# A change to a kernel

A Trainium2 kernel in raw Bass. Each change is traced through the code before it is run; then its result is given, and at the end why.

## The inputs

The reference program's inputs, by name, type and shape:

~~~text
L0_attn_x: float32 [1, 2048, 128]
L0_attn_in_proj_w: float32 [772, 128]
L0_attn_conv_w: float32 [512, 4]
L0_attn_conv_b: float32 [512]
L0_attn_dt_bias: float32 [4]
L0_attn_A_log: float32 [4]
L0_attn_D: float32 [4]
L0_attn_norm_w: float32 [256]
L0_attn_out_proj_w: float32 [128, 256]
L0_attn_ln_w: float32 [128]
L0_attn_ln_b: float32 [128]
L0_ffn_wqkv: float32 [2, 128, 1536]
L0_ffn_q_scale: float32 [2, 64]
L0_ffn_k_scale: float32 [2, 64]
L0_ffn_wo: float32 [2, 512, 128]
L0_ffn_ln_g: float32 [2, 128]
L0_ffn_ln_b: float32 [2, 128]
L0_ffn_w1: float32 [2, 128, 682]
L0_ffn_b1: float32 [2, 682]
L0_ffn_w2: float32 [2, 341, 128]
L0_ffn_b2: float32 [2, 128]
L1_attn_w_down_q: float32 [64, 128]
L1_attn_w_down_kv: float32 [64, 128]
L1_attn_w_up_q: float32 [1024, 64]
L1_attn_w_up_k: float32 [1024, 64]
L1_attn_w_up_v: float32 [1024, 64]
L1_attn_w_out: float32 [128, 1024]
L1_attn_ln_scale: float32 [128]
L1_attn_ln_bias: float32 [128]
L1_ffn_input_ids: int32 [2, 64]
L1_ffn_gate_w: float32 [16, 128]
L1_ffn_gate_b: float32 [16]
L1_ffn_w13: float32 [16, 128, 128]
L1_ffn_w2: float32 [16, 128, 64]
L1_ffn_w13_s: float32 [128, 128]
L1_ffn_w2_s: float32 [128, 64]
~~~

## The kernel

This version passes the check below. Parts that the changes do not touch are left out, as marked.

~~~python
import concourse.bass as bass
from concourse import mybir
from concourse.alu_op_type import AluOpType as ALU
from contextlib import ExitStack
import numpy as np
F32 = mybir.dt.float32
F32R = mybir.dt.float32r
BF16 = mybir.dt.bfloat16
ACT = mybir.ActivationFunctionType
AX = mybir.AxisListType
P = 128
D = 128
S = 2048
T = S // P
CH = 512
NC = S // CH
EPS = 1e-5
class Chain:
    def __init__(self, eng, sem):
        self.eng, self.sem, self.n = eng, sem, 0
    def __call__(self, ins):
        self.n += 1
        ins.then_inc(self.sem, 1)
        self.eng.wait_ge(self.sem, self.n)
class Space:
# ... lines 26 to 33 left out
    def sb(self, name, shape, dt=F32):
        return self.stack.enter_context(self.nc.sbuf_tensor(f"{self.name}.{name}", shape, dt))
    def ps(self, name, shape, dt=F32):
        return self.stack.enter_context(self.nc.psum_tensor(f"{self.name}_{name}", shape, dt))
    def sem(self, name):
        holder = self.nc.semaphore(f"{self.name}_{name}")
        sem = holder.__enter__()
        Space.used.append((holder, sem))
        return sem
def clear_semaphores(nc):
    with nc.Block() as block:
        @block.gpsimd
        def _(pool):
            for _, sem in Space.used:
                pool.sem_clear(sem)
    while Space.used:
        Space.used.pop()[0].__exit__(None, None, None)
def normalise(nc, name, src, dst, scale=None, shift=None, residual=None):
    with Space(nc, name) as sp:
        stats = sp.sb("stats", [P, T, 6])
        moments = sp.sb("moments", [P, T, 2])
        spread = sp.sb("spread", [P, T])
        eps = sp.sb("eps", [P, 1])
        order, var_ready, std_ready = sp.sem("order"), sp.sem("var"), sp.sem("std")
        scaled, eps_ready, shifted = sp.sem("scaled"), sp.sem("eps_ready"), sp.sem("shifted")
        with nc.Block() as block:
            @block.vector
            def _(dve):
                nc.vector.memset(eps[:], EPS).then_inc(eps_ready, 1)
                for t in range(T):
                    nc.vector.bn_stats(stats[:, t], src[:, t]).then_inc(order, 1)
                for t in range(T):
                    dve.wait_ge(order, t + 1)
# ... lines 67 to 69 left out
                link = Chain(dve, order)
# ... lines 71 to 77 left out
                else:
                    for t in range(T):
                        nc.vector.scalar_tensor_tensor(out=dst[:, t], in0=src[:, t], scalar=moments[:, t, 0:1],
                                                       in1=scale, op0=ALU.subtract, op1=ALU.mult).then_inc(scaled, 1)
# ... lines 82 to 86 left out
            if scale is not None:
                @block.gpsimd
                def _(pool):
                    nc.gpsimd.tensor_tensor(residual[:], residual[:], shift.unsqueeze(1).broadcast_to([P, T, D]),
                                            ALU.add).then_inc(shifted, 1)
            @block.scalar
            def _(act):
                act.wait_ge(eps_ready, 1)
                act.wait_ge(var_ready, 1)
                nc.scalar.activation(spread[:], moments[:, :, 1], ACT.Sqrt,
                                     bias=eps[:, 0:1]).then_inc(std_ready, 1)
HEADS_S, HEAD_S, STATE = 4, 64, 128
INNER = HEADS_S * HEAD_S
TAPS = 4
def state_space(nc, dram, const, x_tok, out_tok):
    ident, upto, after, ones = const["ident"], const["upto"], const["after"], const["ones"]
    HP = HEADS_S * P
    with Space(nc, "ss") as sp:
        w_xbc = sp.sb("w_xbc", [P, 4 * P])
        w_zdt = sp.sb("w_zdt", [P, INNER + HEADS_S])
        conv_w = sp.sb("conv_w", [P, 4, TAPS])
        conv_b = sp.sb("conv_b", [P, 4])
        rows = sp.sb("rows", [P, 3 * HEADS_S + 2 * D])
        norm_w = sp.sb("norm_w", [P, 2])
        w_out = sp.sb("w_out", [P, 2, D])
        xbc = sp.sb("xbc", [P, 4, S])
        gate = sp.sb("gate", [P, T, INNER])
        dt = sp.sb("dt", [P, T, HEADS_S])
        decay = sp.sb("decay", [P, T, HEADS_S])
# ... lines 116 to 122 stand in the diff
            proj = sa.ps("proj", [P, 4, CH])
            zdt = sa.ps("zdt", [P, 2, CH])
            turn_done, xT_ready, pads = sa.sem("turn_done"), sa.sem("xT_ready"), sa.sem("pads")
            proj_done, raw_ready, conv_done = sa.sem("proj_done"), sa.sem("raw_ready"), sa.sem("conv_done")
            zdt_done, z_read, order = sa.sem("zdt_done"), sa.sem("z_read"), sa.sem("order")
            with nc.Block() as block:
                @block.sync
                def _(sync):
                    for dst, src in ((w_xbc, "w_xbc"), (w_zdt, "w_zdt"), (conv_w, "conv_w"), (conv_b, "conv_b"),
                                     (rows, "ss_rows"), (norm_w, "norm_w"), (w_out, "w_out_s")):
                        sync.dma_start(dst[:], dram[src]).then_inc(w_loaded, 16)
                @block.gpsimd
                def _(pool):
                    nc.gpsimd.memset(raw[:, :, 0:TAPS - 1], 0.0).then_inc(pads, 1)
                @block.tensor
                def _(pe):
                    pe.wait_ge(const["x_loaded"], 16)
                    pe.wait_ge(const["loaded"], const["count"])
                    for g in range(NC):
                        if g >= 2:
                            pe.wait_ge(xT_ready, g - 1)
                        for k in range(4):
                            ins = nc.tensor.transpose(turned[:, g % 2, k * P:(k + 1) * P], x_tok[:, 4 * g + k],
# ... lines 146 to 158 stand in the diff
                            if n >= 4:
# ... lines 160 to 165 stand in the diff
                        act.wait_ge(turn_done, g + 1)
                        nc.scalar.activation(xT[:, g * CH:(g + 1) * CH], turned[:, g % 2], ACT.Copy)\
                            .then_inc(xT_ready, 1)
# ... lines 169 to 180 stand in the diff
                            n = ct * NC + c
# ... lines 182 to 262 stand in the diff
            return ap.unsqueeze(2).broadcast_to([P, HEADS_S, width])
        with Space(nc, "ssc") as sc:
            xb = sc.sb("xb", [P, 2, 3 * P])
            steps = sc.sb("steps", [P, 2, HP])
            fade = sc.sb("fade", [P, 2, HP])
            gram = sc.sb("gram", [P, 2, P])
            mix = sc.sb("mix", [P, 2, HP])
            x_dt = sc.sb("x_dt", [P, 2, INNER])
            x_st = sc.sb("x_st", [P, 2, INNER])
            x_sk = sc.sb("x_sk", [P, 2, INNER])
            state = sc.sb("state", [P, 2, INNER])
            y = sc.sb("y", [P, INNER])
            turned = sc.ps("turned", [P, 2, CH])
            between = sc.ps("between", [P, 2, CH])
            y_ps = sc.ps("y_ps", [P, 2, CH])
# ... lines 278 to 284 stand in the diff
                @block.tensor
                def _(pe):
                    def front(c):
                        cols = slice(c * P, (c + 1) * P)
                        if c >= 2:
                            pe.wait_ge(m["xb_ready"], c - 1)
                            pe.wait_ge(m["fade_ready"], c - 1)
                        for k in range(3):
                            nc.tensor.transpose(turned[:, c % 2, k * P:(k + 1) * P], xbc[:, k, cols], ident[:])
# ... lines 294 to 297 left out
                        nc.tensor.matmul(between[:, c % 2], after[:], steps[:, c % 2], start=True, stop=True)\
                            .then_inc(m["front"], 1)
                    front(0)
                    for c in range(T):
# ... lines 302 to 305 left out
                        if c >= 2:
                            pe.wait_ge(m["y_read"], c - 1)
                        for h in range(HEADS_S):
                            nc.tensor.matmul(y_ps[:, c % 2, h * HEAD_S:(h + 1) * HEAD_S],
                                             mix[:, c % 2, h * P:(h + 1) * P],
                                             x_dt[:, c % 2, h * HEAD_S:(h + 1) * HEAD_S], start=True, stop=True)
                        pe.wait_ge(m["state_ready"], c + 1)
                        nc.tensor.matmul(y_ps[:, c % 2, INNER:], xbc[:, 3, c * P:(c + 1) * P], state[:, c % 2],
                                         start=True, stop=True).then_inc(m["y_done"], 1)
                        nc.tensor.matmul(st_ps[:, 0:INNER], xb[:, c % 2, INNER:], x_st[:, c % 2],
                                         start=True, stop=True).then_inc(m["st_done"], 1)
                @block.gpsimd
                def _(pool):
                    def steps_of(c):
                        if c >= 2:
                            pool.wait_ge(m["front"], c - 1)
                        nc.gpsimd.tensor_tensor(steps[:, c % 2].rearrange(h4, h=HEADS_S),
                                                upto[:].unsqueeze(1).broadcast_to([P, HEADS_S, P]),
                                                per_head(decay[:, c], P), ALU.mult).then_inc(m["steps_ready"], 1)
                    nc.gpsimd.memset(state[:, 0], 0.0).then_inc(m["state_ready"], 1)
                    steps_of(0)
                    for c in range(T):
                        if c + 1 < T:
                            steps_of(c + 1)
                        pool.wait_ge(m["xb_ready"], c + 1)
                        if c >= 2:
                            pool.wait_ge(m["st_done"], c - 1)
                            pool.wait_ge(m["gated"], c - 1)
                        x = xb[:, c % 2, 0:INNER].rearrange(h4, h=HEADS_S)
                        for dst, by in ((x_dt, dt[:, c]), (x_sk, skip), (x_st, dt_after[:, c])):
                            ins = nc.gpsimd.tensor_tensor(dst[:, c % 2].rearrange(h4, h=HEADS_S), x, per_head(by),
                                                          ALU.mult)
# ... lines 338 to 343 stand in the diff
                            act.wait_ge(m["st_done"], c - 1)
                            act.wait_ge(m["x_ready"], c - 1)
                        nc.scalar.activation(xb[:, c % 2], turned[:, c % 2, 0:3 * P], ACT.Copy)\
                            .then_inc(m["xb_ready"], 1)
# ... lines 348 to 353 stand in the diff
                    def mixes(c):
                        dve.wait_ge(m["front"], c + 1)
                        nc.vector.tensor_tensor(gram[:, c % 2], gs_ps[:, 0:P], upto[:], ALU.mult)\
                            .then_inc(m["gram_ready"], 1)
                        dve.wait_ge(m["gram_ready"], c + 1)
                        dve.wait_ge(m["fade_ready"], c + 1)
                        if c >= 2:
                            dve.wait_ge(m["y_done"], c - 1)
                        nc.vector.tensor_tensor(mix[:, c % 2].rearrange(h4, h=HEADS_S),
                                                fade[:, c % 2].rearrange(h4, h=HEADS_S),
                                                gram[:, c % 2].unsqueeze(1).broadcast_to([P, HEADS_S, P]), ALU.mult)\
                            .then_inc(m["mix_ready"], 1)
                    mixes(0)
# ... lines 367 to 381 stand in the diff
                                                     y_ps[:, c % 2, INNER:].rearrange(h4, h=HEADS_S),
                                                     per_head(grow_upto[:, c]), ALU.mult))
                        nc.vector.tensor_tensor(y[:], y[:], y_ps[:, c % 2, 0:INNER], ALU.add).then_inc(m["y_read"], 1)
                        dve.wait_ge(m["y_read"], c + 1)
# ... lines 386 to 400 stand in the diff
                    def turn(t):
                        if t >= 2:
                            pe.wait_ge(m["yT_ready"], t - 1)
                        for k in range(2):
                            ins = nc.tensor.transpose(turned[:, t % 2, k * P:(k + 1) * P], gate[:, t, k * P:(k + 1) * P],
                                                      ident[:])
                        ins.then_inc(m["turn_done"], 1)
                    turn(0)
                    for t in range(T):
# ... lines 410 to 433 stand in the diff
                        nc.scalar.activation(yT[:, t % 2], turned[:, t % 2, 0:INNER], ACT.Copy)\
                            .then_inc(m["yT_ready"], 1)
# ... lines 436 to 447 stand in the diff
    normalise(nc, "n0", out_tok, out_tok)
    clear_semaphores(nc)
DEPTH = 2
HEADS_L, HEAD_L, WINDOW = 8, 64, 64
INNER_L = HEADS_L * HEAD_L
PAIRS = HEADS_L // 2
KEYS = WINDOW + P
HIDDEN = 341
# ... lines 456 to 461 left out
def attention_layer(nc, dram, const, tables, layer, src, dst):
    with Space(nc, f"la{layer}") as sp:
# ... lines 464 to 470 left out
def project_qkv(nc, dram, const, tables, layer, src, wo, qkT, v, inverse):
    ident, plain_turns, wqkv, rows = const["ident"], tables["turns"], tables["wqkv"], tables["rows"]
    LAG = 3
    SLOTS = LAG + 1
    QK = 2 * INNER_L
    with Space(nc, f"lp{layer}") as s:
# ... lines 477 to 479 left out
        square = s.sb("square", [P, 2, QK])
        rotated = s.sb("rotated", [P, SLOTS, QK])
        crossed = s.sb("crossed", [P, 2, QK])
        turned = s.ps("turned", [P, 2, CH])
        qk_ps = s.ps("qk_ps", [P, 2, 2, CH])
        v_ps = s.ps("v_ps", [P, 2, CH])
        m = {n: s.sem(n) for n in ("turn_done", "low_ready", "high_ready", "zeroed", "qk_done", "v_done", "v_read",
# ... lines 487 to 497 left out
        with nc.Block() as block:
            @block.sync
            def _(sync):
                sync.dma_start(wo[:], dram[f"wo{layer}"]).then_inc(m["wo_loaded"], 16)
                sync.wait_ge(m["wo_loaded"], 16)
            @block.tensor
            def _(pe):
# ... lines 505 to 511 left out
                def project(t):
                    h = hT[:, t * P:(t + 1) * P]
                    pe.wait_ge(m["low_ready"], t // 4 + 1)
                    pe.wait_ge(m["high_ready"], t // 4 + 1)
                    if t >= 2:
                        pe.wait_ge(m["square_ready"], t - 1)
                        pe.wait_ge(m["sin_done"], t - 1)
                    for k in range(2):
                        ins = nc.tensor.matmul(qk_ps[:, t % 2, k], h, wqkv[:, cols(k)], start=True, stop=True)
                    ins.then_inc(m["qk_done"], 1)
                    if t >= 2:
                        pe.wait_ge(m["v_read"], t - 1)
                    nc.tensor.matmul(v_ps[:, t % 2], h, wqkv[:, cols(2)], start=True, stop=True)\
                        .then_inc(m["v_done"], 1)
# ... lines 526 to 549 left out
            def _(act):
                def take_low(g):
                    act.wait_ge(m["turn_done"], g + 1)
                    nc.scalar.activation(hT[0:64, cols(g)], turned[0:64, g % 2], ACT.Copy).then_inc(m["low_ready"], 1)
# ... lines 554 to 559 left out
                def root(t):
                    act.wait_ge(m["clipped"], t + 1)
                    nc.scalar.activation(inverse[:, t], inverse[:, t], ACT.Sqrt).then_inc(m["root_ready"], 1)
                def take_v(t):
                    act.wait_ge(m["v_done"], t + 1)
                    nc.scalar.activation(v[:, t], v_ps[:, t % 2], ACT.Copy).then_inc(m["v_read"], 1)
# ... lines 566 to 585 left out
            def _(dve):
# ... lines 587 to 592 left out
                def cosines(t):
# ... lines 594 to 597 left out
                    nc.vector.tensor_tensor(by_head(rotated[:, t % SLOTS]), heads_of(t), angles(t, 0, 0, HEAD_L),
                                            ALU.mult).then_inc(m["cos_done"], 1)
# ... lines 600 to 608 left out
                def norms(t):
                    dve.wait_ge(m["square_ready"], t + 1)
                    nc.vector.tensor_reduce(inverse[:, t], square[:, t % 2].rearrange("p (h d) -> p h d", d=HEAD_L), AX.X,
                                            ALU.add).then_inc(m["summed"], 1)
# ... lines 613 to 632 left out
            def _(pool):
# ... lines 634 to 636 left out
                for g in range(NC):
                    tiles = slice(4 * g, 4 * g + 4)
                    nc.gpsimd.tensor_tensor(turns[:, tiles], plain_turns[:, tiles], by_angle, ALU.mult)\
                        .then_inc(m["turns_ready"], 1)
                def add(t):
# ... lines 642 to 644 left out
                    nc.gpsimd.tensor_tensor(both, both, crossed[:, t % 2], ALU.add).then_inc(m["added"], 1)
                def scale_keys(t):
# ... lines 647 to 649 left out
                    nc.gpsimd.tensor_tensor(keys, keys, inverse[:, t, HEADS_L:].unsqueeze(2)
                                            .broadcast_to([P, HEADS_L, HEAD_L]), ALU.mult).then_inc(m["scaled"], 1)
# ... lines 652 to 656 left out
def attend_local(nc, const, layer, band, qkT, v, inverse, wo, src, dst):
    ident = const["ident"]
    HH = HEADS_L // 2
    U = 2 * T
    W = 2 * P
    SLOTS = 3
    with Space(nc, f"lt{layer}") as s:
        probs = s.sb("probs", [P, SLOTS, HH, W])
        before = s.sb("before", [P, 2, HH * P])
        own = s.sb("own", [P, 2, HH * P])
        most = s.sb("most", [P, 2, HH])
        bias = s.sb("bias", [P, 2, HH])
        total = s.sb("total", [P, SLOTS, HH])
# ... lines 670 to 673 left out
        prod = s.ps("prod", [P, CH])
        names = ["zeroed", "sim_done", "max_ready", "bias_ready", "exp_done", "recip_ready", "probs_ready",
                 "turn_done", "own_ready", "before_ready", "o_done", "oT_ready", "prod_done", "added"]
        m = {n: s.sem(n) for n in names}
        def first_key(u):
            return WINDOW if u < 2 else 0
        with nc.Block() as block:
# ... lines 681 to 747 left out
            def _(pool):
                nc.gpsimd.memset(probs[:, :, :, 0:P], 0.0).then_inc(m["zeroed"], 1)
                for u in range(U):
                    slot = u % SLOTS
                    pool.wait_ge(m["recip_ready"], u + 1)
                    p = probs[:, slot, :, WINDOW:]
                    nc.gpsimd.tensor_tensor(p, p, total[:, slot].unsqueeze(2).broadcast_to([P, HH, KEYS]),
                                            ALU.mult).then_inc(m["probs_ready"], 1)
            @block.scalar
            def _(act):
                act.wait_ge(m["zeroed"], 1)
                def exps(u):
# ... lines 760 to 764 left out
                    for b in range(2):
                        for k in range(2):
                            slot = 2 * b + k
                            head = half * HH + 2 * k + b
                            ins = nc.scalar.activation(probs[:, u % SLOTS, slot, WINDOW + lo:],
                                                       sim[:, u % 2, b, k * KEYS + lo:(k + 1) * KEYS], ACT.Exp,
                                                       scale=inverse[:, t, head:head + 1],
                                                       bias=bias[:, u % 2, slot:slot + 1],
                                                       accum_out=total[:, u % SLOTS, slot:slot + 1])
# ... lines 774 to 785 left out
            def _(dve):
                def biases(u):
# ... lines 788 to 794 left out
                    nc.vector.scalar_tensor_tensor(out=bias[:, u % 2].rearrange("p (b k) -> p b k", b=2),
# ... lines 796 to 798 left out
                                                   op0=ALU.mult, op1=ALU.mult).then_inc(m["bias_ready"], 1)
                def invert(u):
                    dve.wait_ge(m["exp_done"], u + 1)
                    nc.vector.reciprocal(total[:, u % SLOTS], total[:, u % SLOTS]).then_inc(m["recip_ready"], 1)
# ... lines 803 to 811 left out
                for u in range(U + 3):
# ... lines 813 to 818 left out
                    if u >= 4 and u % 2 == 0:
                        t = (u - 4) // 2
                        dve.wait_ge(m["prod_done"], t + 1)
                        nc.vector.tensor_tensor(dst[:, t], prod[:, 0:D], src[:, t], ALU.add).then_inc(m["added"], 1)
def feed_forward(nc, dram, const, tables, layer, x):
# ... lines 824 to 826 left out
    with Space(nc, f"ff{layer}") as sp:
# ... lines 828 to 836 left out
        stats = sp.sb("stats", [P, T, 6])
        moments = sp.sb("moments", [P, T, 2])
        spread = sp.sb("spread", [P, T])
        eps = sp.sb("eps", [P, 1])
        warm = sp.sb("warm", [P, 1])
        loaded = sp.sem("loaded")
        with Space(nc, f"fp{layer}") as s:
            turned = s.ps("turned", [P, 2, CH])
            a_ps = s.ps("a_ps", [P, 2, CH])
            g_ps = s.ps("g_ps", [P, 2, CH])
            prod = s.ps("prod", [P, 2, CH])
            m = {n: s.sem(n) for n in ("turn_done", "hT_ready", "a_done", "g_done", "gelu_ready", "hidden_ready",
# ... lines 849 to 854 left out
            with nc.Block() as block:
                @block.sync
                def _(sync):
                    for d, n in ((norm, "ffn_norm"), (w1, "w1"), (b1, "b1"), (w2, "w2"), (b2, "b2")):
                        sync.dma_start(d[:], dram[f"{n}{layer}"]).then_inc(loaded, 16)
                    if layer + 1 < DEPTH:
                        load_projection(sync, dram, tables, layer + 1)
                @block.gpsimd
                def _(pool):
                    for g in range(NC):
                        tiles = slice(4 * g, 4 * g + 4)
                        nc.gpsimd.tensor_copy(h[:, tiles, 0:HALF], x[:, tiles, 0:HALF]).then_inc(m["half_ready"], 1)
                    pool.wait_ge(loaded, 5 * 16)
                    pool.wait_ge(m["shift_done"], NC)
                    pool.wait_ge(m["half_ready"], NC)
                    pool.wait_ge(m["h_ready"], NC)
                    for g in range(NC):
                        tiles = slice(4 * g, 4 * g + 4)
                        nc.gpsimd.tensor_tensor(x[:, tiles], x[:, tiles], b2[:].unsqueeze(1).broadcast_to([P, 4, D]),
                                                ALU.add).then_inc(m["biased"], 1)
# ... lines 875 to 923 left out
                def _(act):
# ... lines 925 to 932 left out
                    for g in range(NC):
                        tiles = slice(4 * g, 4 * g + 4)
# ... lines 935 to 946 left out
                def _(dve):
# ... lines 948 to 958 left out
                    def centre(g):
                        tiles = slice(4 * g, 4 * g + 4)
# ... lines 961 to 979 left out
                    def add(t):
# ... lines 981 to 1016 left out
                def _(sync):
                    load_projection(sync, dram, tables, 0)
                    sync.dma_start(band32[:], dram["band"]).then_inc(got, 16)
                    sync.dma_start(tables["turns"][:], dram["turns"]).then_inc(tables["loaded"], 16)
                @block.gpsimd
                def _(pool):
                    nc.gpsimd.memset(tables["moved"][:, 0:1], 0.0)
                    nc.gpsimd.memset(tables["moved"][:, P + 1:], 0.0)
                    nc.gpsimd.tensor_copy(tables["moved"][:, 1:P + 1], const["ident"][:])
                @block.vector
                def _(dve):
                    dve.wait_ge(got, 16)
                    nc.vector.tensor_copy(tables["band"][:], band32[:])
# ... lines 1030 to 1034 left out
            def _(dve):
                nc.vector.tensor_tensor(x[:], x[:], cur[:], ALU.add)
    normalise(nc, "n1", x, x)
HEADS_G, HEAD_G, LATENT = 16, 64, 64
# ... lines 1039 to 1041 left out
RT = 4
QH = QW // 2
# ... lines 1044 to 1047 left out
def latent_attention(nc, dram, const, x, acc):
# ... lines 1049 to 1052 left out
    with Space(nc, "g") as sp:
# ... lines 1054 to 1058 left out
        with Space(nc, "ga") as s:
# ... lines 1060 to 1064 left out
            turned = s.ps("turned", [P, 2, CH])
# ... lines 1066 to 1072 left out
                def _(sync):
                    for d, n in ((norm, "g_norm"), (w_down, "w_down"), (w_v, "w_v"), (w_o, "w_o")):
                        sync.dma_start(d[:], dram[n]).then_inc(m["loaded"], 16)
                    sync.dma_start(waves[:], dram["g_waves"]).then_inc(waves_loaded, 16)
# ... lines 1077 to 1130 left out
                def _(pool):
                    nc.gpsimd.memset(mixers[:, 0:2], 0.0)
# ... lines 1133 to 1142 left out
        bias = sp.sb("bias", [P, 2])
        sums = sp.sb("sums", [P, 2, RT, 2])
# ... lines 1145 to 1150 left out
        turned = sp.ps("turned", [P, CH])
# ... lines 1152 to 1215 left out
            def _(pool):
                nc.gpsimd.memset(near[:], 0.0).then_inc(m["zeroed"], 1)
                for n in range(PIECES):
                    pool.wait_ge(m["first_free"], 2 * n + 2)
                    nc.gpsimd.tensor_tensor(cos_part[:, n % 2], cos_part[:, n % 2], sin_part[:, n % 2], ALU.add)\
                        .then_inc(m["roped"], 1)
                nc.gpsimd.memset(zero[:], 0.0)
                nc.gpsimd.memset(mixed[:], 0.0)
                nc.gpsimd.memset(sums[:], 1.0)
                nc.gpsimd.memset(recip[:], 1.0)
            @block.tensor
            def _(pe):
                pe.wait_ge(w_loaded[0], 16)
                for n in range(PIECES):
                    kind, c_ = n % 2, n // 2
                    for swap in range(2):
                        use = 2 * n + swap
                        if use >= 4:
                            pe.wait_ge(m["first_free"], use - 3)
                        projected(score[:, use % 4], 0, kind, swap, slice(c_ * CH, (c_ + 1) * CH))\
                            .then_inc(m["first_full"], 1)
# ... lines 1237 to 1263 left out
            def _(act):
                for n in range(PIECES):
                    kind, c_ = n % 2, n // 2
                    act.wait_ge(m["roped"], n + 1)
                    if kind == 0 and c_:
                        act.wait_ge(m["k_loaded"], 64 * c_)
                    nc.scalar.activation(first_part(n, 0), cos_part[:, n % 2], ACT.Copy)\
                        .then_inc(m["high_ready"], 1)
# ... lines 1272 to 1301 left out
        def exps(act, slot, w, r, count):
            act.wait_ge(m["bias_ready"], count)
            for k in range(2):
                nc.scalar.activation(probs[:, slot, k * 2 * CH:(k + 1) * 2 * CH],
                                     score[:, 2 * k:2 * k + 2].rearrange("p b n -> p (b n)"), ACT.Exp,
                                     bias=bias[:, slot:slot + 1],
                                     accum_out=sums[:, w, r, k:k + 1]).then_inc(m["exp_done"], 1)
# ... lines 1309 to 1362 left out
        def make_parts(pool, g, j, at, half, kind):
            n = 3 * (2 * half + kind)
            both = raw[:, kind]
            total = both[:, 0:QH]
# ... lines 1367 to 1370 left out
            nc.gpsimd.tensor_tensor(total, total, both[:, QH:], ALU.add).then_inc(m["order"], 1)
# ... lines 1372 to 1378 left out
            nc.gpsimd.tensor_tensor(high, total, zero[:].broadcast_to([P, QH]), ALU.add).then_inc(m["order"], 1)
# ... lines 1380 to 1565 left out
def experts(nc, dram, const, x):
    ident = const["ident"]
    E = EXPERTS
    with Space(nc, "e") as sp:
        xT = sp.sb("xT", [P, S])
# ... lines 1571 to 1577 left out
        with Space(nc, "ea") as s:
# ... lines 1579 to 1588 left out
            total = s.sb("total", [P, T])
            comb = s.sb("comb", [P, T, 64])
            turned = s.ps("turned", [P, 2, CH])
# ... lines 1592 to 1595 left out
            with nc.Block() as block:
                @block.sync
                def _(sync):
                    for d, n in ((router, "router"), (rows, "router_bias"), (lower, "lower"), (copy32, "head_copy")):
                        sync.dma_start(d[:], dram[n]).then_inc(m["loaded"], 16)
                    for d, n in ((w_gate, "w_gate"), (w_up, "w_up_e"), (w_down, "w_down_e")):
                        sync.dma_start(d[:], dram[n]).then_inc(w_loaded, 16)
# ... lines 1603 to 1622 left out
                def _(act):
                    for g in range(NC):
                        act.wait_ge(m["turn_done"], g + 1)
                        nc.scalar.activation(xT[:, g * CH:(g + 1) * CH], turned[:, g % 2], ACT.Copy)\
                            .then_inc(m["xT_ready"], 1)
                    act.wait_ge(m["score_done"], 1)
                    nc.scalar.activation(score[:].rearrange("p t e -> p (t e)"), score_ps[:, 0:T * E], ACT.Sigmoid)\
                        .then_inc(m["score_ready"], 1)
                @block.gpsimd
                def _(pool):
                    nc.gpsimd.memset(comb[:], 0.0).then_inc(m["zeroed"], 1)
                @block.vector
                def _(dve):
                    link = Chain(dve, m["order"])
# ... lines 1637 to 1667 left out
        with Space(nc, "eb") as s:
            hidden = s.sb("hidden", [P, GROUPS, S])
            gated = s.sb("gated", [P, 2, CH])
# ... lines 1671 to 1673 left out
            prod = s.ps("prod", [P, 2, CH])
            m = {n: s.sem(n) for n in ("g_done", "u_done", "silu_ready", "mult_done", "hidden_ready", "prod_done",
                                       "added")}
            with nc.Block() as block:
# ... lines 1678 to 1706 left out
                def _(act):
                    for n in range(NC * GROUPS):
                        act.wait_ge(m["g_done"], n + 1)
                        if n >= 2:
                            act.wait_ge(m["mult_done"], n - 1)
                        nc.scalar.activation(gated[:, n % 2], g_ps[:, n % 2], ACT.Silu).then_inc(m["silu_ready"], 1)
                @block.vector
                def _(dve):
# ... lines 1715 to 1730 left out
                    def add(t):
# ... lines 1732 to 1741 left out
def build(nc, dram, out, stages=4):
    with Space(nc, "top") as top:
# ... lines 1744 to 1746 left out
        const["x_loaded"], const["loaded"] = nc.alloc_semaphore("x_loaded"), nc.alloc_semaphore("consts_loaded")
        const["count"] = 3 * 16
        stored = nc.alloc_semaphore("stored")
        Space.used = []
        with nc.Block() as block:
            @block.sync
            def _(sync):
                sync.dma_start(x_tok[:], dram["x"].rearrange("(t p) d -> p t d", p=P)).then_inc(const["x_loaded"], 16)
                for n in ("ident", "upto", "after"):
                    sync.dma_start(const[n][:], dram[n]).then_inc(const["loaded"], 16)
            @block.vector
            def _(dve):
                nc.vector.memset(const["ones"][:], 1.0)
                dve.wait_ge(const["loaded"], const["count"])
                nc.vector.tensor_copy(const["ident16"][:], const["ident"][:])
# ... lines 1762 to 1773 left out
                def _(sync):
                    sync.dma_start(out.rearrange("(t p) d -> p t d", p=P), last[:]).then_inc(stored, 16)
                    sync.wait_ge(stored, 16)
def _layout(i):
# ... lines 1778 to 1799 left out
    scale = base[None].astype(np.float64) ** power[:, None]
# ... lines 1801 to 1830 left out
    order = np.r_[0:HEAD_G:2, 1:HEAD_G:2]
    turned = np.r_[1:HEAD_G:2, 0:HEAD_G:2]
# ... lines 1833 to 1868 left out
~~~

## The check

Each version is built for the chip and then run in the instruction-level simulator with its race detector on. The run must end, and the outputs must be finite and agree with the reference within bounds. A version can fail by a data race, a semaphore race, a deadlock, NaN or inf, wrong values, a read of memory that it has not written, or a refusal by the build. The simulator fills memory that was never written with NaN and refuses most reads of bytes that still belong to an earlier tile.

## Change 1, to the kernel above

~~~diff
--- before.py
+++ after.py
@@ -116,7 +116,19 @@
         w_loaded = sp.sem("w_loaded")
         dt_bias, a_log, skip = rows[:, 0:4], rows[:, 4:8], rows[:, 8:12]
         ln_w, ln_b = rows[:, 12:12 + D], rows[:, 12 + D:12 + 2 * D]
+        DECAY_MIN = -200.0
+        HT = T * HEADS_S
+        grow = sp.sb("grow", [P, 3, HT])
+        dt_after = sp.sb("dt_after", [P, T, HEADS_S])
         with Space(nc, "ssa") as sa:
+            size = sa.sb("size", [P, T, HEADS_S])
+            top = sa.sb("top", [P, T, HEADS_S])
+            a_exp = sa.sb("a_exp", [P, HEADS_S])
+            e = sa.sb("e", [P, T, HEADS_S])
+            u = sa.sb("u", [P, T, HEADS_S])
+            lu = sa.sb("lu", [P, T, HEADS_S])
+            d_v, d_a, dt_read, sums_done, grown = (sa.sem("d_v"), sa.sem("d_a"), sa.sem("dt_read"),
+                                                   sa.sem("sums_done"), sa.sem("grown"))
             xT = sa.sb("xT", [P, S])
             raw = sa.sb("raw", [P, 2, TAPS - 1 + S])
             turned = sa.ps("turned", [P, 2, CH])
@@ -146,13 +158,7 @@
                                                       ident[:])
                         ins.then_inc(turn_done, 1)
                     pe.wait_ge(w_loaded, 7 * 16)
-                    for ct in range(4):
-                        if ct == 2:
-                            for t in range(T):
-                                if t >= 2:
-                                    pe.wait_ge(z_read, t - 1)
-                                nc.tensor.matmul(zdt[:, t % 2, 0:INNER + HEADS_S], xT[:, t * P:(t + 1) * P], w_zdt[:],
-                                                 start=True, stop=True).then_inc(zdt_done, 1)
+                    def project(ct):
                         for c in range(NC):
                             n = ct * NC + c
                             pe.wait_ge(xT_ready, c + 1)
@@ -160,6 +166,23 @@
                                 pe.wait_ge(raw_ready, n - 3)
                             nc.tensor.matmul(proj[:, n % 4], w_xbc[:, ct * P:(ct + 1) * P],
                                              xT[:, c * CH:(c + 1) * CH], start=True, stop=True).then_inc(proj_done, 1)
+                    def gates(tiles):
+                        for t in tiles:
+                            if t >= 2:
+                                pe.wait_ge(z_read, t - 1)
+                            nc.tensor.matmul(zdt[:, t % 2, 0:INNER + HEADS_S], xT[:, t * P:(t + 1) * P], w_zdt[:],
+                                             start=True, stop=True).then_inc(zdt_done, 1)
+                    project(0)
+                    project(1)
+                    gates(range(0, 8))
+                    project(2)
+                    gates(range(8, T))
+                    project(3)
+                    pe.wait_ge(d_v, 3)
+                    flat = decay[:].rearrange("p t h -> p (t h)")
+                    for k, mask in enumerate((upto, after, ones)):
+                        ins = nc.tensor.matmul(turned[:, 0, k * HT:(k + 1) * HT], mask[:], flat, start=True, stop=True)
+                    ins.then_inc(sums_done, 1)
                 @block.scalar
                 def _(act):
                     for g in range(NC):
@@ -169,12 +192,7 @@
                     def silu(ct):
                         act.wait_ge(conv_done, ct + 1)
                         nc.scalar.activation(xbc[:, ct], xbc[:, ct], ACT.Silu, bias=conv_b[:, ct:ct + 1])
-                    for ct in range(4):
-                        if ct == 2:
-                            for t in range(T):
-                                act.wait_ge(zdt_done, t + 1)
-                                nc.scalar.activation(dt[:, t], zdt[:, t % 2, INNER:INNER + HEADS_S], ACT.Copy)
-                                nc.scalar.activation(gate[:, t], zdt[:, t % 2, 0:INNER], ACT.Silu).then_inc(z_read, 1)
+                    def raws(ct):
                         if ct >= 2:
                             act.wait_ge(conv_done, ct - 1)
                         for c in range(NC):
@@ -182,81 +200,78 @@
                             act.wait_ge(proj_done, n + 1)
                             nc.scalar.activation(raw[:, ct % 2, TAPS - 1 + c * CH:TAPS - 1 + (c + 1) * CH],
                                                  proj[:, n % 4], ACT.Copy).then_inc(raw_ready, 1)
-                        if ct:
-                            silu(ct - 1)
+                    def gates(tiles):
+                        for t in tiles:
+                            act.wait_ge(zdt_done, t + 1)
+                            nc.scalar.activation(dt[:, t], zdt[:, t % 2, INNER:INNER + HEADS_S], ACT.Copy)\
+                                .then_inc(dt_read, 1)
+                            nc.scalar.activation(gate[:, t], zdt[:, t % 2, 0:INNER], ACT.Silu).then_inc(z_read, 1)
+                    raws(0)
+                    raws(1)
+                    gates(range(0, 8))
+                    raws(2)
+                    gates(range(8, T))
+                    raws(3)
+                    silu(0)
+                    silu(1)
+                    silu(2)
+                    nc.scalar.activation(a_exp[:], a_log, ACT.Exp).then_inc(d_a, 1)
+                    act.wait_ge(d_v, 1)
+                    nc.scalar.activation(e[:], size[:], ACT.Exp, scale=-1.0).then_inc(d_a, 1)
+                    act.wait_ge(d_v, 2)
+                    nc.scalar.activation(lu[:], u[:], ACT.Ln).then_inc(d_a, 1)
+                    act.wait_ge(sums_done, 1)
+                    nc.scalar.activation(grow[:], turned[:, 0, 0:3 * HT].rearrange("p (k n) -> p k n", k=3), ACT.Exp)\
+                        .then_inc(grown, 1)
                     silu(3)
                 @block.vector
                 def _(dve):
                     link = Chain(dve, order)
                     dve.wait_ge(pads, 1)
                     dve.wait_ge(w_loaded, 7 * 16)
-                    for ct in range(4):
+                    def conv(ct, middle=None):
+                        middle = middle or {}
                         dve.wait_ge(raw_ready, NC * (ct + 1))
                         link(nc.vector.tensor_scalar(xbc[:, ct], raw[:, ct % 2, 0:S], conv_w[:, ct, 0:1], None,
                                                      ALU.mult))
                         for k in range(1, TAPS):
+                            if k in middle:
+                                middle[k]()
                             ins = nc.vector.scalar_tensor_tensor(out=xbc[:, ct], in0=raw[:, ct % 2, k:k + S],
                                                                  scalar=conv_w[:, ct, k:k + 1], in1=xbc[:, ct],
                                                                  op0=ALU.mult, op1=ALU.add)
                             if k < TAPS - 1:
                                 link(ins)
                         ins.then_inc(conv_done, 1)
-        DECAY_MIN = -200.0
-        HT = T * HEADS_S
-        grow = sp.sb("grow", [P, 3, HT])
-        dt_after = sp.sb("dt_after", [P, T, HEADS_S])
-        with Space(nc, "ssb") as sb_:
-            size = sb_.sb("size", [P, T, HEADS_S])
-            top = sb_.sb("top", [P, T, HEADS_S])
-            a_exp = sb_.sb("a_exp", [P, HEADS_S])
-            e = sb_.sb("e", [P, T, HEADS_S])
-            u = sb_.sb("u", [P, T, HEADS_S])
-            lu = sb_.sb("lu", [P, T, HEADS_S])
-            sums = sb_.ps("sums", [P, CH])
-            d_v, d_a, order, sums_done, grown = (sb_.sem("d_v"), sb_.sem("d_a"), sb_.sem("order"),
-                                                 sb_.sem("sums_done"), sb_.sem("grown"))
-            with nc.Block() as block:
-                @block.vector
-                def _(dve):
-                    link = Chain(dve, order)
-                    link(nc.vector.tensor_tensor(dt[:], dt[:], dt_bias.unsqueeze(1).broadcast_to([P, T, HEADS_S]),
-                                                 ALU.add))
-                    link(nc.vector.scalar_tensor_tensor(out=size[:], in0=dt[:], scalar=-1.0, in1=dt[:], op0=ALU.mult,
-                                                        op1=ALU.max))
-                    nc.vector.tensor_scalar(top[:], dt[:], 0.0, None, ALU.max).then_inc(d_v, 1)
-                    dve.wait_ge(d_a, 2)
-                    link(nc.vector.tensor_scalar(u[:], e[:], 1.0, None, ALU.add))
-                    nc.vector.scalar_tensor_tensor(out=e[:], in0=u[:], scalar=-1.0, in1=e[:], op0=ALU.add,
-                                                   op1=ALU.subtract).then_inc(d_v, 1)
-                    dve.wait_ge(d_a, 3)
-                    dve.wait_ge(d_v, 2)
-                    link(nc.vector.tensor_tensor(lu[:], lu[:], e[:], ALU.subtract))
-                    link(nc.vector.tensor_tensor(dt[:], top[:], lu[:], ALU.add))
-                    link(nc.vector.tensor_tensor(decay[:], dt[:],
-                                                 a_exp[:].unsqueeze(1).broadcast_to([P, T, HEADS_S]), ALU.mult))
-                    nc.vector.tensor_scalar(decay[:], decay[:], -1.0, DECAY_MIN, ALU.mult, ALU.max).then_inc(d_v, 1)
+                    def sizes():
+                        dve.wait_ge(dt_read, T)
+                        link(nc.vector.tensor_tensor(dt[:], dt[:], dt_bias.unsqueeze(1).broadcast_to([P, T, HEADS_S]),
+                                                     ALU.add))
+                        link(nc.vector.scalar_tensor_tensor(out=size[:], in0=dt[:], scalar=-1.0, in1=dt[:],
+                                                            op0=ALU.mult, op1=ALU.max))
+                        nc.vector.tensor_scalar(top[:], dt[:], 0.0, None, ALU.max).then_inc(d_v, 1)
+                    def tails():
+                        dve.wait_ge(d_a, 2)
+                        link(nc.vector.tensor_scalar(u[:], e[:], 1.0, None, ALU.add))
+                        nc.vector.scalar_tensor_tensor(out=e[:], in0=u[:], scalar=-1.0, in1=e[:], op0=ALU.add,
+                                                       op1=ALU.subtract).then_inc(d_v, 1)
+                    def decays():
+                        dve.wait_ge(d_a, 3)
+                        dve.wait_ge(d_v, 2)
+                        link(nc.vector.tensor_tensor(lu[:], lu[:], e[:], ALU.subtract))
+                        link(nc.vector.tensor_tensor(dt[:], top[:], lu[:], ALU.add))
+                        link(nc.vector.tensor_tensor(decay[:], dt[:],
+                                                     a_exp[:].unsqueeze(1).broadcast_to([P, T, HEADS_S]), ALU.mult))
+                        nc.vector.tensor_scalar(decay[:], decay[:], -1.0, DECAY_MIN, ALU.mult, ALU.max).then_inc(d_v, 1)
+                    conv(0)
+                    conv(1)
+                    conv(2, {3: sizes})
+                    conv(3, {2: tails, 3: decays})
+                    for k in range(2):
+                        nc.vector.tensor_scalar(w_out[:, k], w_out[:, k], norm_w[:, k:k + 1], None, ALU.mult)
                     dve.wait_ge(grown, 1)
                     nc.vector.tensor_tensor(dt_after[:], dt[:], grow[:, 1].rearrange("p (t h) -> p t h", h=HEADS_S),
                                             ALU.mult)
-                    for k in range(2):
-                        nc.vector.tensor_scalar(w_out[:, k], w_out[:, k], norm_w[:, k:k + 1], None, ALU.mult)
-                @block.scalar
-                def _(act):
-                    nc.scalar.activation(a_exp[:], a_log, ACT.Exp).then_inc(d_a, 1)
-                    act.wait_ge(d_v, 1)
-                    nc.scalar.activation(e[:], size[:], ACT.Exp, scale=-1.0).then_inc(d_a, 1)
-                    act.wait_ge(d_v, 2)
-                    nc.scalar.activation(lu[:], u[:], ACT.Ln).then_inc(d_a, 1)
-                    act.wait_ge(sums_done, 1)
-                    nc.scalar.activation(grow[:], sums[:, 0:3 * HT].rearrange("p (k n) -> p k n", k=3), ACT.Exp)\
-                        .then_inc(grown, 1)
-                @block.tensor
-                def _(pe):
-                    pe.wait_ge(d_v, 3)
-                    flat = decay[:].rearrange("p t h -> p (t h)")
-                    for k, mask in enumerate((upto, after, ones)):
-                        ins = nc.tensor.matmul(sums[:, k * HT:(k + 1) * HT], mask[:], flat, start=True, stop=True)
-                    ins.then_inc(sums_done, 1)
         grow_upto = grow[:, 0].rearrange("p (t h) -> p t h", h=HEADS_S)
         grow_all = grow[:, 2].rearrange("p (t h) -> p t h", h=HEADS_S)
         def per_head(ap, width=HEAD_S):
@@ -278,7 +293,7 @@
             gs_ps = sc.ps("gs_ps", [P, CH])
             st_ps = sc.ps("st_ps", [P, CH])
             names = ["steps_ready", "front", "xb_ready", "fade_ready", "gram_ready", "mix_ready", "x_ready",
-                     "y_done", "st_done", "state_ready", "y_read", "dve", "gated"]
+                     "y_done", "st_done", "state_ready", "y_read", "dve", "gated", "state_scaled"]
             m = {n: sc.sem(n) for n in names}
             h4 = "p (h q) -> p h q"
             with nc.Block() as block:
@@ -338,6 +353,14 @@
                         ins.then_inc(m["x_ready"], 1)
                 @block.scalar
                 def _(act):
+                    def scale_state(c):
+                        act.wait_ge(m["state_ready"], c + 1)
+                        if c >= 1:
+                            act.wait_ge(m["y_done"], c)
+                        for h in range(HEADS_S):
+                            part = slice(h * HEAD_S, (h + 1) * HEAD_S)
+                            nc.scalar.activation(state[:, (c + 1) % 2, part], state[:, c % 2, part], ACT.Copy,
+                                                 scale=grow_all[:, c, h:h + 1]).then_inc(m["state_scaled"], 1)
                     for c in range(T):
                         act.wait_ge(m["front"], c + 1)
                         if c >= 2:
@@ -348,6 +371,8 @@
                         if c >= 2:
                             act.wait_ge(m["mix_ready"], c - 1)
                         nc.scalar.activation(fade[:, c % 2], between[:, c % 2], ACT.Exp).then_inc(m["fade_ready"], 1)
+                        if c >= 1:
+                            scale_state(c - 1)
                 @block.vector
                 def _(dve):
                     link = Chain(dve, m["dve"])
@@ -367,15 +392,14 @@
                     for c in range(T):
                         if c + 1 < T:
                             mixes(c + 1)
-                        dve.wait_ge(m["state_ready"], c + 1)
-                        nxt = state[:, (c + 1) % 2]
+                        if c + 1 < T:
+                            nxt = state[:, (c + 1) % 2]
+                            dve.wait_ge(m["state_scaled"], HEADS_S * (c + 1))
+                            dve.wait_ge(m["st_done"], c + 1)
+                            nc.vector.tensor_tensor(nxt, nxt, st_ps[:, 0:INNER], ALU.add)\
+                                .then_inc(m["state_ready"], 1)
                         if c >= 1:
-                            dve.wait_ge(m["y_done"], c)
-                        link(nc.vector.tensor_tensor(nxt.rearrange(h4, h=HEADS_S),
-                                                     state[:, c % 2].rearrange(h4, h=HEADS_S),
-                                                     per_head(grow_all[:, c]), ALU.mult))
-                        dve.wait_ge(m["st_done"], c + 1)
-                        nc.vector.tensor_tensor(nxt, nxt, st_ps[:, 0:INNER], ALU.add).then_inc(m["state_ready"], 1)
+                            dve.wait_ge(m["gated"], c)
                         dve.wait_ge(m["y_done"], c + 1)
                         dve.wait_ge(m["x_ready"], c + 1)
                         link(nc.vector.tensor_tensor(y[:].rearrange(h4, h=HEADS_S),
@@ -386,15 +410,17 @@
                         link(nc.vector.tensor_tensor(y[:], y[:], x_sk[:, c % 2], ALU.add))
                         nc.vector.tensor_tensor(gate[:, c], gate[:, c], y[:], ALU.mult).then_inc(m["gated"], 1)
         with Space(nc, "ssd") as sd:
-            square = sd.sb("square", [P, INNER])
+            stats = sd.sb("stats", [P, T, 6])
+            moments = sd.sb("moments", [P, T, 2])
             total = sd.sb("total", [P, T])
             rms = sd.sb("rms", [P, T])
             yT = sd.sb("yT", [P, 2, INNER])
             eps = sd.sb("eps", [P, 1])
             turned = sd.ps("turned", [P, 2, CH])
-            prod = sd.ps("prod", [P, 2, CH])
+            PROD = 6
+            prod = sd.ps("prod", [P, PROD, CH])
             m = {n: sd.sem(n) for n in ("turn_done", "yT_ready", "prod_done", "out_ready", "total_ready", "rms_ready",
-                                        "order", "eps_ready", "sq")}
+                                        "order", "eps_ready", "mean_sq")}
             with nc.Block() as block:
                 @block.tensor
                 def _(pe):
@@ -410,24 +436,20 @@
                         if t + 1 < T:
                             turn(t + 1)
                         pe.wait_ge(m["yT_ready"], t + 1)
-                        if t >= 2:
-                            pe.wait_ge(m["out_ready"], t - 1)
+                        if t >= PROD:
+                            pe.wait_ge(m["out_ready"], t - PROD + 1)
                         for k in range(2):
-                            ins = nc.tensor.matmul(prod[:, t % 2, 0:D], yT[:, t % 2, k * P:(k + 1) * P], w_out[:, k],
+                            ins = nc.tensor.matmul(prod[:, t % PROD, 0:D], yT[:, t % 2, k * P:(k + 1) * P], w_out[:, k],
                                                    start=(k == 0), stop=(k == 1))
                         ins.then_inc(m["prod_done"], 1)
                 @block.scalar
                 def _(act):
                     for t in range(T):
-                        if t:
-                            act.wait_ge(m["sq"], t)
-                        nc.scalar.activation(square[:], gate[:, t], ACT.Square, accum_out=total[:, t:t + 1])\
-                            .then_inc(m["sq"], 1)
-                    act.wait_ge(m["sq"], T)
-                    act.wait_ge(m["eps_ready"], 1)
-                    nc.scalar.activation(rms[:], total[:], ACT.Sqrt, bias=eps[:, 0:1], scale=1.0 / INNER)\
-                        .then_inc(m["total_ready"], 1)
-                    for t in range(T):
+                        if t == PROD:
+                            act.wait_ge(m["eps_ready"], 1)
+                            act.wait_ge(m["mean_sq"], 1)
+                            nc.scalar.activation(rms[:], total[:], ACT.Sqrt, bias=eps[:, 0:1])\
+                                .then_inc(m["total_ready"], 1)
                         act.wait_ge(m["turn_done"], t + 1)
                         if t >= 2:
                             act.wait_ge(m["prod_done"], t - 1)
@@ -436,12 +458,22 @@
                 @block.vector
                 def _(dve):
                     nc.vector.memset(eps[:], EPS).then_inc(m["eps_ready"], 1)
+                    for t in range(T):
+                        nc.vector.bn_stats(stats[:, t], gate[:, t]).then_inc(m["order"], 1)
+                    for t in range(T):
+                        dve.wait_ge(m["order"], t + 1)
+                        ins = nc.vector.bn_aggr(moments[:, t], stats[:, t])
+                    link = Chain(dve, m["order"])
+                    link.n = T
+                    link(ins)
+                    link(nc.vector.tensor_tensor(total[:], moments[:, :, 0], moments[:, :, 0], ALU.mult))
+                    nc.vector.tensor_tensor(total[:], total[:], moments[:, :, 1], ALU.add).then_inc(m["mean_sq"], 1)
                     dve.wait_ge(m["total_ready"], 1)
                     nc.vector.reciprocal(rms[:], rms[:]).then_inc(m["rms_ready"], 1)
                     dve.wait_ge(m["rms_ready"], 1)
                     for t in range(T):
                         dve.wait_ge(m["prod_done"], t + 1)
-                        nc.vector.scalar_tensor_tensor(out=out_tok[:, t], in0=prod[:, t % 2, 0:D],
+                        nc.vector.scalar_tensor_tensor(out=out_tok[:, t], in0=prod[:, t % PROD, 0:D],
                                                        scalar=rms[:, t:t + 1], in1=x_tok[:, t], op0=ALU.mult,
                                                        op1=ALU.add).then_inc(m["out_ready"], 1)
         normalise(nc, "ssn", out_tok, out_tok, ln_w, ln_b, x_tok)
~~~

### Trace

1. Hunks in order.
 - Space "ssa": `grow` and `dt_after` move ahead of it. It gains `size, top, a_exp, e, u, lu` and semaphores `d_v, d_a, dt_read, sums_done, grown`.
 - PE: `project` and `gates` interleave; the three sums go to `turned[:, 0]` instead of a separate bank.
 - ACT: `raws`/`gates` split, silus later, softplus activations appended.
 - DVE: `conv` takes callbacks `sizes`, `tails`, `decays`. Block "ssb" is removed.
 - Scan: ACT `scale_state` with `state_scaled` replaces the DVE multiply. The last state update goes, and a `gated` wait appears.
 - "ssd": bn_stats replaces Square, `prod` has 6 slots, and Sqrt sits at t == 6.

2. Space. "ssa" PSUM holds turned 2 + proj 4 + zdt 2 = 8 banks, with no new tensor. "ssd" holds turned 2 + prod 6 = 8 banks, exactly 16 KiB. "ssc" already holds 2+2+2+1+1 = 8, so nothing outside takes a bank. The new SBUF tensors are 256 B each or smaller; semaphores grow by one in net.

3. PE against ACT in "ssa".
 - project(0): n = 0..3 free. project(1): n = 4..7 wait `raw_ready` 1..4, from raws(0).
 - gates 0..7: t = 2 waits `z_read` 1, t = 7 waits 6. ACT reaches its gates after raws(1), whose eight projections are already issued.
 - project(2): n = 8..11 wait 5..8. ACT raws(2) waits `conv_done` 1, and conv(0) needs only `raw_ready` 4.
 - gates 8..15, then project(3): n = 12..15 wait 9..12, from raws(2). raws(3) waits `conv_done` 2.
 The orders on PE and ACT match item for item.

4. Can the callbacks close a cycle?
 - conv(2) at k = 3 calls `sizes`, which waits `dt_read` 16. That comes from ACT gates 8..15, which precede raws(3) and need only PE gates after project(2). conv(2) is not needed there.
 - conv(3) needs `raw_ready` 16; raws(3) needs `conv_done` 2, already given.
 - At k = 2 `tails` waits `d_a` 2. ACT passes silu(2) at `conv_done` 3, issues a_exp (1), then e after `d_v` 1 (2). `tails` raises `d_v` to 2, ACT does Ln (3), `decays` raises `d_v` to 3, PE sums, ACT grow, then silu(3) at `conv_done` 4.
 silu(3) stands after the grow wait, and `decays` does not wait on grow, so the chain runs out.

5. Data in those callbacks.
 - dt: ACT writes sixteen slices, and DVE updates in place only after `dt_read` 16. The ScalarE queue is strict FIFO by the Trainium skill's PSUM page, and every dt copy now carries its own increment.
 - size is linked before `top` increments `d_v`, so `d_v` 1 covers both. e in place follows u linked, and Ln reads u at `d_v` 2.
 - `decays` waits `d_a` 3 and `d_v` 2, covering a_exp, lu, top and e. dt and decay are linked.
 - In conv(3) the k = 1 op was linked before `tails`; k = 2 is linked before `decays`. The callbacks touch no xbc, and the final k = 3 op alone raises `conv_done`.
 - raw slot 0 is rewritten by raws(2) after `conv_done` 1. The earlier conv(0) ops were linked, so its reads are finished.

6. Does the sum matmul overwrite `turned[:, 0]` while ACT still copies it? Group g = 2 was its last user. `project` makes PE pass `pe.wait_ge(xT_ready, c + 1)` up to 4 long before. Columns 0..191 lie in one bank, each written by a single start/stop matmul with no open group beside it. The mask `ones` was written in an earlier block. `sums_done` orders ACT's read.

7. dt_after reads dt (linked) and grow after `grown`. w_out is scaled after `w_loaded` 112, waited at the top of the DVE program. norm_w is covered by the same wait.

8. Scan state, by hand.
 - c = 0: ACT iteration 1 runs scale_state(0) after `state_ready` 1 (the memset), writing all of slot 1 in four parts of 64 columns; `state_scaled` 4. DVE waits 4 and `st_done` 1, adds, `state_ready` 2. Slot 1 is thus fully written before the add reads it.
 - c = 1: ACT iteration 2 waits `state_ready` 2 and `y_done` 1, so PE's y(0) has read slot 0 before it is rewritten. `state_scaled` 8.
 - c = 14: ACT iteration 15 runs scale_state(14); `state_scaled` 60 = 4*15. DVE raises `state_ready` to 16, which PE needs at c = 15.
 `scale=grow_all[:, c, h:h + 1]` is a [128,1] operand, a form ScalarE takes; the factor is the same as before.

9. Is st_ps overwritten before the DVE add reads it? PE at chunk c waits `state_ready` c+1, raised by the add of c-1, before y(c) and then st(c). At c = 15 the wait is 16, from the add of c = 14. The last st product is simply unused.

10. Cycle in the scan? ACT iteration c needs `state_ready` c, from DVE iteration c-2, which uses fade of c-1 and `state_scaled` 4(c-1), both from ACT iteration c-1. PE's y(c-2) needs `state_ready` c-1. Each dependence goes backwards. Lines 302 to 305 are left out, unaltered by the change.

11. y: the removed multiply carried a link. The new `dve.wait_ge(m["gated"], c)` makes the previous gate product finish before y is overwritten. At c = 15 it asks 15, present.

12. "ssd" values: mean squared plus variance over 256 elements is the mean square, and Sqrt now adds eps without 1/INNER. A row of 256 fits the same six-number stats that `normalise` uses on 128. `link.n = T` then waits 17 = 16 + 1; DVE's strict FIFO covers the earlier aggregates.

13. "ssd" waits: t = 6 on PE waits `out_ready` 1, the reader of slot 0; t = 15 waits 10, the reader of tile 9 in slot 3. DVE out(0) needs `rms_ready`, hence ACT's Sqrt, issued before yT(6). ACT gets there after yT(0..5), whose last wait is `prod_done` 4, which PE reaches without `out_ready`. `mean_sq` depends on DVE alone. With a lead of six slots and Sqrt exactly at t = 6 the pipeline advances.

14. Forecast: no fault found. The riskiest new access is ACT's write of the other state slot, closed by `act.wait_ge(m["y_done"], c)`. Next is reuse of `turned[:, 0]`, closed by the `xT_ready` waits. A pass is expected.

Verdict before the run: it passes the check (chance of passing: 88 in 100).

### Result

The version passed the check.

## Why change 1 passed

A near version failed with a data race:

~~~text
RaceCondition: Single-core race (core 0)
WRITE(ssc.y) without proper synchronization with prior op READ(ssc.y) which is DVE instruction #137, but this WRITE is only synchronized with DVE instructions through #136.
Prior Instruction I-1251 : DVE TensorTensor wait:S[ssc_dve]>=30 out=[dt.float32@ss.gate_set+3584:[[4096, 128], [1, 256]]] in=[dt.float32@ss.gate_set+3584:[[4096, 128], [1, 256]], dt.float32@ssc.y_set:[[256, 128], [1, 256]]] op=AluOpType.mult  update:S[ssc_gated]++1
[cut]
~~~

From that version to this one:

~~~diff
--- before.py
+++ after.py
@@ -399,4 +399,6 @@
                             nc.vector.tensor_tensor(nxt, nxt, st_ps[:, 0:INNER], ALU.add)\
                                 .then_inc(m["state_ready"], 1)
+                        if c >= 1:
+                            dve.wait_ge(m["gated"], c)
                         dve.wait_ge(m["y_done"], c + 1)
                         dve.wait_ge(m["x_ready"], c + 1)
~~~

The weak place is reuse of `y` on the Vector engine. `y` has one slot, and each chunk's first product into `y[:]` must follow the previous chunk's `nc.vector.tensor_tensor(gate[:, c], gate[:, c], y[:], ALU.mult)`. That read increments only `gated`.

In the kernel before the change, the linked product into `nxt` stood in between on the same queue; its `link` wait protected the read. Moving that product to the Scalar engine removed the link.

For c up to 14, `mixes(c + 1)` still waits on `gram_ready`, raised by a later Vector instruction than the gate product. At c = 15 neither `mixes` nor the state update runs.

The near version fails exactly there. Its reader is I-1251 on `gate_set+3584`, and 3584 = 14 × 256, so it is chunk 14. `wait:S[ssc_dve]>=30` fits two links a chunk over 15 chunks. The write is likely chunk 15's first product into `y`, ordered only through #136 while the reader is #137.

`dve.wait_ge(m["gated"], c)` asks 15 there and orders the pair. The rule that decides comes from the message: the checker wants the earlier Vector read covered by a wait. The Trainium skill's VectorE page says the drain is no data-visibility fence, measured for read-after-write; a write after a read on the chip was not run.

The trace in hindsight. The forecast was right. Step 11 decided it: the removed product carried a link, and the `gated` wait, 15 at the last chunk, replaces it. It did not note that only c = 15 depends on that wait, since `gram_ready` covers the earlier chunks, and step 14 ranked the state slot as riskier.

Step 2 is false in "The new SBUF tensors are 256 B each or smaller": `stats` in "ssd" is [P, 16, 6] in fp32, 384 B a partition. The removed `square` took 1024 B, so "ssd" does not grow, and the pass shows that the rest fits. Step 3 miscounts in "raws(1), whose eight projections": raws(1) reads four, and eight is the count of raws(0) and raws(1) together; its order argument stands.

Step 10 leaves the unprinted parts of the tensor program, lines 294 to 297 and 302 to 305, unread; the pass settles that no deadlock arises there in the simulator.

To carry over. When an instruction with a completion wait moves to another engine, list every earlier read on the old queue which that wait also covered, and check the last trip, where conditional neighbours that gave the same cover no longer run.
